# A change to a kernel

A Trainium2 kernel in Tile for eight cores. Each change is traced through the code before it is run; then its result is given, and at the end why.

## The inputs

From the reference program:

~~~python
kernel_name = 'mk_seq_postln_d1_jaxref_r8_56b916'
_drawn_inputs = setup_float32
def setup_float32(seed: int=0):
    np.random.seed(seed)
    _w = jnp.asarray
    def _L0_attn_setup():
        import jax, jax.numpy as jnp
        import numpy as np
        D_MODEL = 256
        N_QUERY = 4
        N_HEAD = 8
        D_HEAD = D_MODEL // (N_QUERY * N_HEAD)
        D_KV = D_HEAD * N_HEAD
        BATCH, SEQ = (2, 256)
        key = jax.random.key(0)
        ks = jax.random.split(key, 5)
        w_scale = 1.0 / np.sqrt(D_MODEL).astype(np.float32)
        x = jax.random.normal(ks[0], (BATCH, SEQ, D_MODEL), jnp.float32)
        Wq = jax.random.normal(ks[1], (D_MODEL, D_MODEL), jnp.float32) * w_scale
        Wk = jax.random.normal(ks[2], (D_KV, D_MODEL), jnp.float32) * w_scale
        Wv = jax.random.normal(ks[3], (D_KV, D_MODEL), jnp.float32) * w_scale
        memory = jax.random.normal(ks[4], (D_KV, D_KV), jnp.float32) * 0.02
        memory_norm = jnp.ones((D_KV, 1), jnp.float32)
        memory_weight = jnp.ones((1,), jnp.float32)
        return dict(x=x, Wq=Wq, Wk=Wk, Wv=Wv, memory=memory, memory_norm=memory_norm, memory_weight=memory_weight)
    _L0_attn_in = _L0_attn_setup()
    def _L0_ffn_setup():
        import jax, jax.numpy as jnp
        import numpy as np
        D_MODEL = 256
        D_EXPERT = 1024
        EPS = 1e-08
        def ternary_quant(w):
            scale = jnp.mean(jnp.abs(w)) + EPS
            q = jnp.clip(jnp.round(w / scale), -1.0, 1.0) * scale
            return w + jax.lax.stop_gradient(q - w)
        key = jax.random.key(0)
        k_x, k_up, k_gate, k_down = jax.random.split(key, 4)
        std_in = 1.0 / np.sqrt(D_MODEL)
        std_exp = 1.0 / np.sqrt(D_EXPERT)
        return {'x': jax.random.normal(k_x, (4, 256, D_MODEL), dtype=jnp.float32), 'W_up': jax.random.normal(k_up, (D_EXPERT, D_MODEL), dtype=jnp.float32) * std_in, 'W_gate': jax.random.normal(k_gate, (D_EXPERT, D_MODEL), dtype=jnp.float32) * std_in, 'W_down': jax.random.normal(k_down, (D_MODEL, D_EXPERT), dtype=jnp.float32) * std_exp}
    _L0_ffn_in = _L0_ffn_setup()
    _d = {'L0_attn_x': _L0_attn_in['x'], 'L0_attn_Wq': _L0_attn_in['Wq'], 'L0_attn_Wk': _L0_attn_in['Wk'], 'L0_attn_Wv': _L0_attn_in['Wv'], 'L0_attn_memory': _L0_attn_in['memory'], 'L0_attn_memory_norm': _L0_attn_in['memory_norm'], 'L0_attn_memory_weight': _L0_attn_in['memory_weight'], 'L0_ffn_W_up': _L0_ffn_in['W_up'], 'L0_ffn_W_gate': _L0_ffn_in['W_gate'], 'L0_ffn_W_down': _L0_ffn_in['W_down']}
    _x0 = _d['L0_attn_x']
    _d['L0_attn_x'] = jax.random.normal(jax.random.fold_in(jax.random.key(0), 1), (2, 1024, 256), dtype=_x0.dtype)
    del _x0
    return _d
def setup_float32(seed=0):
    import zlib
    import numpy as np
    out = dict(_drawn_inputs(seed))
    spreads = {'L0_attn_memory_norm': (1.0, 0.2)}
    factors = {}
    for name, (base, spread) in spreads.items():
        noise = np.random.default_rng([zlib.crc32(name.encode()), seed]).standard_normal(out[name].shape)
        drawn = base * np.exp(spread * noise) if base else spread * noise
        out[name] = jnp.asarray(drawn.astype(out[name].dtype))
    for name, factor in factors.items():
        out[name] = (out[name] * factor).astype(out[name].dtype)
    return out
def setup_inputs():
    return {k: jnp.asarray(v).astype(jnp.bfloat16) for k, v in setup_float32(0).items()}
~~~

## The kernel

This version passes the check below.

~~~python
import concourse.bass as bass
import concourse.tile as tile
from concourse import mybir
from concourse.libnrt import (
    PhysicalAddress,
    get_dma_mask_from_physical,
    logical_to_physical_core_id,
)
from concourse.masks import make_identity
FP32 = mybir.dt.float32
BF16 = mybir.dt.bfloat16
I32 = mybir.dt.int32
ALU = mybir.AluOpType
AF = mybir.ActivationFunctionType
AX = mybir.AxisListType
ENG = mybir.EngineType
NH, NQ, DH, D, T, E = 8, 4, 8, 256, 1024, 1024
SCALE = float(DH) ** -0.5
def input_shard_spec():
    return {"L0_attn_x": ("core_a", None, None)}
def compute(nc, tc, ins, yall, cp, wp, ppool, ps_o, ps_m):
    x = ins["L0_attn_x"]
    wq, wk, wv = ins["L0_attn_Wq"], ins["L0_attn_Wk"], ins["L0_attn_Wv"]
    mem, mnorm, mweight = ins["L0_attn_memory"], ins["L0_attn_memory_norm"], ins["L0_attn_memory_weight"]
    wup, wgate, wdown = ins["L0_ffn_W_up"], ins["L0_ffn_W_gate"], ins["L0_ffn_W_down"]
    V, S, P, G, SP = nc.vector, nc.scalar, nc.tensor, nc.gpsimd, nc.sync
    xs = cp.tile([128, 4, 2, D], BF16, name="xs")
    wqs = cp.tile([128, 2, D], BF16, name="wqs")
    wks = cp.tile([64, D], BF16, name="wks")
    wvs = cp.tile([64, D], BF16, name="wvs")
    mem2b = cp.tile([128, 2, 65], BF16, name="mem2b")
    mw = cp.tile([128, 1], BF16, name="mw")
    ident = cp.tile([128, 128], BF16, name="ident")
    wqp = cp.tile([128, 2, NQ, 2, 128], BF16, name="wqp")
    wkp = cp.tile([128, 2, 2, 128], BF16, name="wkp")
    va = cp.tile([128, 8, NH, DH + 1], BF16, name="va")
    ones = cp.tile([128, 128], FP32, name="ones")
    wut = cp.tile([128, 2, E], BF16, name="wut")
    wgt = cp.tile([128, 2, E], BF16, name="wgt")
    wdt = cp.tile([128, 8, D], BF16, name="wdt")
    S.dma_start(out=wqs[:], in_=wq[:, :].rearrange("(o p) d -> p o d", p=128))
    S.dma_start(out=wks[:], in_=wk[:, :])
    S.preload_act_table(AF.Exp)
    wz = cp.tile([128, 128], BF16, name="wz")
    V.memset(wz[:].bitcast(I32), 0)
    V.memset(wqp[:].bitcast(I32), 0)
    make_identity(nc, ident[:])
    G.memset(wkp[:], 0.0)
    G.dma_start(out=wvs[:], in_=wv[:, :])
    G.memset(va[:, :, :, DH : DH + 1], 1.0)
    G.memset(ones[:], 1.0)
    G.dma_start(out=mw[:], in_=mweight[None, :].to_broadcast([128, 1]))
    mem2 = cp.tile([128, 2, 65], FP32, name="mem2")
    G.memset(mem2b[:], 0.0)
    for o in range(2):
        G.dma_start(out=mem2b[o * 64 : o * 64 + 64, o, 0:64], in_=mem[:, :])
        G.dma_start(out=mem2b[o * 64 : o * 64 + 64, o, 64:65], in_=mnorm[:, :])
    G.tensor_copy(mem2[:], mem2b[:])
    j = SP.partition_id() & 3
    for c in range(4):
        off = ((j + c) & 3) * 256
        SP.dma_start(
            out=xs[:, c, :, :],
            in_=x[0, bass.ds(off, 256), :].rearrange("(t p) d -> p t d", p=128),
        )
    SP.dma_start_transpose(out=wut[:], in_=wup[:, :])
    SP.dma_start_transpose(out=wgt[:], in_=wgate[:, :])
    SP.dma_start_transpose(out=wdt[:], in_=wdown[:, :])
    wvt = cp.tile([128, 2, 64], BF16, name="wvt")
    xt = cp.tile([128, 8, 2, 128], BF16, name="xt")
    kp = cp.tile([128, 2, T], BF16, name="kp")
    qp = cp.tile([128, 2, 2, NQ, 128], BF16, name="qp")
    hpool = tc.tile_pool(name="ps_h", bufs=1, space=bass.MemoryType.PSUM)
    ps_h = hpool.__enter__()
    hb = [ps_h.tile([128, 512], FP32, name="hb%d" % n) for n in range(6)]
    ho = ps_o.tile([128, 512], FP32, name="ho", tag="o")
    wqT = [hb[n][:, 0:128].bitcast(BF16) for n in (0, 1)]
    xT = [hb[n][:, 0:128].bitcast(BF16).rearrange("p (dh t) -> p dh t", dh=2) for n in (2, 3)]
    q0 = [hb[n][:, 0:256] for n in (4, 5)]
    k0 = [hb[n][:, 128:256] for n in (0, 3)]
    wkT = ho[:, 0:64].bitcast(BF16).rearrange("p (dh q) -> p dh q", dh=2)
    hm = ps_m.tile([128, 512], FP32, name="m", tag="m")
    def warm_head(n):
        for _ in range(n):
            P.matmul(hm[:, 0:128], wz[:], wz[:], start=True, stop=True)
    warm_head(19)
    for dh in range(2):
        for o in range(2):
            P.transpose(
                wqT[dh][:, o * 128 : (o + 1) * 128], wqs[:, o, dh * 128 : (dh + 1) * 128], ident[:]
            )
    wqp_v = wqp[:].rearrange("p dh q g (r i) -> p dh (q g r) i", r=4)
    V.tensor_copy(wqp_v[:, 0, :, 0:8], wqT[0].rearrange("p (n i) -> p n i", i=8))
    S.copy(wqp_v[:, 1, :, 0:8], wqT[1].rearrange("p (n i) -> p n i", i=8))
    wqc = cp.tile([128, 2, D], BF16, name="wqc")
    G.tensor_copy(wqc[:].rearrange("p dh (n i) -> p dh n i", i=8), wqp_v[:, :, :, 0:8])
    for dh in range(2):
        P.transpose(wkT[:, dh, :], wks[:, dh * 128 : (dh + 1) * 128], ident[0:64, 0:64])
    V.tensor_copy(
        wkp[:].rearrange("p dh g (r i) -> p (dh g r) i", r=4)[:, :, 0:8],
        wkT.rearrange("p dh (n i) -> p (dh n) i", i=8),
    )
    warm_head(4)
    def x_transpose(dst, c, t):
        for dh in range(2):
            P.transpose(dst[:, dh, :], xs[:, c, t, dh * 128 : (dh + 1) * 128], ident[:])
    def k_proj(dst, g, lo, n):
        for dh in range(2):
            P.matmul(
                dst.rearrange("p (t s) -> p t s", t=n),
                wkp[:, dh, g, :],
                xt[:, lo : lo + n, dh, :],
                start=dh == 0,
                stop=dh == 1,
            )
    def q_proj(dst, g, b, qs=range(NQ)):
        for k, q in enumerate(qs):
            for dh in range(2):
                P.matmul(
                    dst[:, k * 128 : (k + 1) * 128],
                    wqp[:, dh, q, g, :],
                    xt[:, b, dh, :],
                    start=dh == 0,
                    stop=dh == 1,
                )
    def v_proj(dst, c):
        for t in range(2):
            for dh in range(2):
                P.matmul(
                    dst[:, t * 64 : (t + 1) * 64],
                    xt[:, c * 2 + t, dh, :],
                    wvt[:, dh, :],
                    start=dh == 0,
                    stop=dh == 1,
                )
    def v_evac(src, c):
        V.tensor_copy(
            va[:, 2 * c : 2 * c + 2, :, 0:8], src.rearrange("p (t h i) -> p t h i", t=2, h=NH)
        )
    x_transpose(xT[0], 0, 0)
    x_transpose(xT[1], 0, 1)
    S.copy(xt[:, 0], xT[0])
    V.tensor_copy(xt[:, 1], xT[1])
    warm_head(4)
    k_proj(k0[0], 0, 0, 1)
    q_proj(q0[0], 0, 0, (0, 1))
    V.tensor_copy(kp[:, 0, 0:128], k0[0])
    q_proj(q0[1], 0, 0, (2, 3))
    k_proj(k0[1], 0, 1, 1)
    V.tensor_copy(qp[:, 0, 0, 0:2, :], q0[0].rearrange("p (q s) -> p q s", q=2))
    S.copy(qp[:, 0, 0, 2:4, :], q0[1].rearrange("p (q s) -> p q s", q=2))
    V.tensor_copy(kp[:, 0, 128:256], k0[1])
    hpool.__exit__(None, None, None)
    order = [
        (t, h) for c in range(4) for g in range(2) for t in (2 * c, 2 * c + 1) for h in range(4 * g, 4 * g + 4)
    ]
    units = [(0, t, h) for t, h in order]
    units += [(1, t, h) for t in range(8) for h in range(4)]
    left = {4: 0, 5: 0, 6: 0, 7: 0}
    a, b = (4, 5, 7), (4, 5, 6)
    for hs in (a, b, a, b, (5, 6, 7), (4, 6, 7), a, b, a, (6, 7, 6), (7, 6)):
        for h in hs:
            units.append((1, left[h], h))
            left[h] += 1
    groups = [units[u : u + 3] for u in range(0, len(units), 3)]
    NG = len(groups)
    sc, pts, ops = {}, {}, {}
    spool = tc.tile_pool(name="ps_s", bufs=2, space=bass.MemoryType.PSUM, reuse_waits="tile")
    ps_s = spool.__enter__()
    def scores(i):
        sc[i] = ps_s.tile([128, 1536], FP32, name="sps", tag="s")
        for k, (b, t, h) in enumerate(groups[i]):
            g, r = h // 4, h % 4
            P.matmul(
                sc[i][:, k * 512 : (k + 1) * 512],
                kp[32 * r : 32 * r + 32, g, t * 128 : (t + 1) * 128],
                qp[32 * r : 32 * r + 32, g, b, :, :],
                start=True,
                stop=True,
            )
    def expo(i):
        n = len(groups[i]) * 512
        pts[i] = ppool.tile([128, 1536], BF16, name="pt")
        S.activation(pts[i][:, 0:n], sc[i][:, 0:n], AF.Exp, scale=SCALE)
    def pv(i, only=None):
        for k, (b, t, h) in enumerate(groups[i]):
            if only is not None and b != only:
                continue
            first = b not in ops
            if first:
                ops[b] = ps_o.tile([128, 512], FP32, name="ops", tag="o")
            for q in range(NQ):
                o = (h * NQ + q) * (DH + 1)
                P.matmul(
                    ops[b][:, o : o + DH + 1],
                    pts[i][:, k * 512 + q * 128 : k * 512 + (q + 1) * 128],
                    va[:, t, h, :],
                    start=first and q == 0,
                    stop=t == 7,
                    skip_group_check=True,
                )
    scores(0)
    m = ps_m.tile([128, 512], FP32, name="m", tag="m")
    k_proj(m[:, 0:256], 1, 0, 2)
    V.tensor_copy(kp[:, 1, 0:256], m[:, 0:256])
    scores(1)
    for n, pool in ((0, ps_o), (1, ps_m)):
        q1 = pool.tile([128, 512], FP32, name="q1", tag="o" if n == 0 else "m")
        q_proj(q1, 1, 0, (2 * n, 2 * n + 1))
        V.tensor_copy(
            qp[:, 1, 0, 2 * n : 2 * n + 2, :], q1[:, 0:256].rearrange("p (q s) -> p q s", q=2)
        )
    slots = {i: [] for i in range(NG)}
    def xchunk(c, vc, wv_too=False):
        mm = ps_m.tile([128, 512], FP32, name="m", tag="m")
        xTc = mm[:, 0:256].bitcast(BF16).rearrange("p (t dh s) -> p t dh s", t=2, dh=2)
        wvT = mm[:, 384:448].bitcast(BF16).rearrange("p (dh q) -> p dh q", dh=2)
        if vc is not None:
            v_proj(mm[:, 256:384], vc)
        if wv_too:
            for dh in range(2):
                P.transpose(wvT[:, dh, :], wvs[:, dh * 128 : (dh + 1) * 128], ident[0:64, 0:64])
        if c is not None:
            for t in range(2):
                x_transpose(xTc[:, t], c, t)
            V.tensor_copy(xt[:, 2 * c : 2 * c + 2], xTc)
        if wv_too:
            V.tensor_copy(wvt[:], wvT)
        if vc is not None:
            v_evac(mm[:, 256:384], vc)
    def kchunk(c, g, vc=None):
        mm = ps_m.tile([128, 512], FP32, name="m", tag="m")
        if vc is not None:
            v_proj(mm[:, 256:384], vc)
        k_proj(mm[:, 0:256], g, 2 * c, 2)
        if vc is not None:
            v_evac(mm[:, 256:384], vc)
        V.tensor_copy(kp[:, g, c * 256 : (c + 1) * 256], mm[:, 0:256])
    slots[0].append(lambda: xchunk(1, None, True))
    slots[1].append(lambda: kchunk(1, 0, 0))
    slots[2].append(lambda: kchunk(1, 1))
    slots[4].append(lambda: xchunk(2, 1))
    slots[5].append(lambda: kchunk(2, 0))
    slots[6].append(lambda: kchunk(2, 1))
    slots[8].append(lambda: xchunk(3, 2))
    slots[9].append(lambda: kchunk(3, 0))
    slots[10].append(lambda: kchunk(3, 1, 3))
    def qb(g):
        mm = ps_m.tile([128, 512], FP32, name="m", tag="m")
        q_proj(mm, g, 1)
        V.tensor_copy(qp[:, g, 1, :, :], mm[:].rearrange("p (q s) -> p q s", q=NQ))
    slots[12].append(lambda: qb(0))
    slots[14].append(lambda: qb(1))
    sg = cp.tile([128, 2, 256], FP32, name="sg")
    qe = cp.tile([128, 2, 256], FP32, name="qe")
    base = cp.tile([128, 2, D], FP32, name="base")
    wmix = cp.tile([128, 1], FP32, name="wmix")
    wcmp = cp.tile([128, 1], FP32, name="wcmp")
    held = {}
    def qc(o):
        if o == 0:
            held["qc"] = ps_m.tile([128, 512], FP32, name="m", tag="m")
        for dh in range(2):
            P.matmul(
                held["qc"][:, o * 256 : (o + 1) * 256].rearrange("p (t s) -> p t s", t=2),
                wqc[:, dh, o * 128 : (o + 1) * 128],
                xt[:, 0:2, dh, :],
                start=dh == 0,
                stop=dh == 1,
            )
    def elu():
        mm = held["qc"][:].rearrange("p (o s) -> p o s", o=2)
        th = cp.tile([128, 1], FP32, name="th")
        S.activation(th[:], mw[:], AF.Tanh, scale=0.5)
        S.activation(qe[:], mm, AF.Exp)
        V.tensor_scalar(wmix[:], th[:], 0.5, 0.5, ALU.mult, ALU.add)
        V.tensor_scalar(wcmp[:], th[:], -0.5, 0.5, ALU.mult, ALU.add)
        V.tensor_scalar(qe[:], qe[:], 1.0, -1.0, ALU.min, ALU.add)
        V.scalar_tensor_tensor(sg[:], mm, 0.0, qe[:], ALU.max, ALU.add)
    def amem_half(b, o):
        if o == 0:
            held["am"] = ps_m.tile([128, 512], FP32, name="m", tag="m")
        P.matmul(
            held["am"][:, o * 130 : (o + 1) * 130],
            sg[:, o, b * 128 : (b + 1) * 128],
            mem2[:].rearrange("p o f -> p (o f)"),
            start=True,
            stop=True,
        )
    def amem(b):
        amem_half(b, 1)
        av = held["am"][:, 0:260].rearrange("p (q f) -> p q f", q=NQ)
        rd = wp.tile([128, NQ], FP32, name="rd")
        V.reciprocal(rd[:], av[:, :, 64])
        V.tensor_scalar(rd[:], rd[:], wmix[:], None, ALU.mult)
        bv = base[:, b, :].rearrange("p (h q i) -> p q h i", h=NH, q=NQ)
        V.tensor_tensor(
            bv,
            av[:, :, 0:64].rearrange("p q (h i) -> p q h i", h=NH),
            rd[:].unsqueeze(2).unsqueeze(3).to_broadcast([128, NQ, NH, DH]),
            ALU.mult,
        )
        V.tensor_tensor(bv, bv, xs[:, 0, b, :].rearrange("p (q h i) -> p q h i", q=NQ, h=NH), ALU.add)
    slots[16].append(lambda: (qc(0), qc(1)))
    slots[18].append(elu)
    for b in range(2):
        slots[19 + 2 * b].append(lambda b=b: (amem_half(b, 0), amem(b)))
    red = cp.tile([128, 12], FP32, name="red")
    scl = cp.tile([128, 3], FP32, name="scl")
    thr = cp.tile([128, 3], FP32, name="thr")
    nthr = cp.tile([128, 3], FP32, name="nthr")
    hsu = cp.tile([128, 1], FP32, name="hsu")
    call = cp.tile([128, 1], FP32, name="call")
    sgd = cp.tile([128, 1], FP32, name="sgd")
    wts = (wut, wgt, wdt)
    tu = cp.tile([128, 2, E], BF16, name="tu")
    tg = cp.tile([128, 2, E], BF16, name="tg")
    td = cp.tile([128, 8, D], BF16, name="td")
    terns = (tu, tg, td)
    def flat(t):
        return t[:].rearrange("p a b -> p (a b)")
    def abs_piece(k, i):
        V.tensor_reduce(
            red[:, k * 4 + i : k * 4 + i + 1],
            flat(wts[k])[:, i * 512 : (i + 1) * 512],
            AX.X,
            ALU.add,
            apply_absolute_value=True,
        )
    for n, s0 in enumerate((3, 3, 4, 5, 6, 7, 7, 8, 9, 10, 11, 11)):
        slots[s0].append(lambda n=n: abs_piece(n // 4, n % 4))
    def scales():
        mm = ps_m.tile([128, 512], FP32, name="m", tag="m")
        P.matmul(mm[:, 0:12], ones[:], red[:], start=True, stop=True)
        V.tensor_reduce(scl[:], mm[:, 0:12].rearrange("p (k i) -> p k i", k=3), AX.X, ALU.add)
        V.tensor_scalar(scl[:], scl[:], 1.0 / (D * E), 1e-8, ALU.mult, ALU.add)
        V.tensor_scalar(thr[:], scl[:], 0.5, None, ALU.mult)
        V.tensor_scalar(nthr[:], scl[:], -0.5, None, ALU.mult)
        V.tensor_copy(hsu[:], thr[:, 0:1])
        V.tensor_tensor(sgd[:], scl[:, 1:2], scl[:, 2:3], ALU.mult)
        V.tensor_tensor(call[:], sgd[:], hsu[:], ALU.mult)
    def ternary(k, i):
        n = wts[k].shape[1] if k < 2 else 4
        if k < 2:
            w, o = wts[k][:, :, i * 512 : (i + 1) * 512], terns[k][:, :, i * 512 : (i + 1) * 512]
        else:
            w, o = wts[k][:, i * 4 : (i + 1) * 4, :], terns[k][:, i * 4 : (i + 1) * 4, :]
        neg = wp.tile([128, 1024], BF16, name="neg")
        nv = neg[:].rearrange("p (a b) -> p a b", a=n)
        V.tensor_scalar(nv, w, nthr[:, k : k + 1], None, ALU.is_lt)
        V.tensor_scalar(o, w, thr[:, k : k + 1], None, ALU.is_gt)
        V.tensor_tensor(o, o, nv, ALU.subtract)
    slots[15].append(scales)
    for s0, k, i in ((17, 0, 0), (20, 1, 0), (24, 0, 1), (26, 1, 1), (30, 2, 0), (32, 2, 1)):
        slots[s0].append(lambda k=k, i=i: ternary(k, i))
    eps = cp.tile([128, 1], FP32, name="eps")
    G.memset(eps[:], 1e-5)
    def sqrt_act(ag, tag):
        v = wp.tile([128, 1], FP32, name="v" + tag)
        S.activation(v[:], ag[:, 1:2], AF.Sqrt, bias=eps[:])
        return v
    def rstd(ag, r, tag, X=V):
        v = wp.tile([128, 1], FP32, name="v" + tag)
        w = wp.tile([128, 1], FP32, name="w" + tag)
        y0 = wp.tile([128, 1], FP32, name="ya" + tag)
        y1 = wp.tile([128, 1], FP32, name="yb" + tag)
        a0 = wp.tile([128, 1], FP32, name="aa" + tag)
        a1 = wp.tile([128, 1], FP32, name="ab" + tag)
        X.tensor_scalar(v[:], ag[:, 1:2], 1e-5, None, ALU.add)
        X.tensor_scalar(
            y0[:].bitcast(I32), v[:].bitcast(I32), -0.5, float(0x5F3759DF), ALU.mult, ALU.add
        )
        X.tensor_scalar(w[:], v[:], 0.0625, None, ALU.mult)
        X.tensor_scalar(a0[:], y0[:], v[:], y0[:], ALU.mult, ALU.mult)
        X.tensor_scalar(y1[:], a0[:], -3.0, y0[:], ALU.add, ALU.mult)
        X.tensor_scalar(a1[:], y1[:], w[:], y1[:], ALU.mult, ALU.mult)
        X.tensor_scalar(r, a1[:], -0.75, y1[:], ALU.add, ALU.mult)
    rec_all = cp.tile([128, 2, NQ * NH], FP32, name="rec_all")
    zs = cp.tile([128, 2, D], FP32, name="zs")
    ags = cp.tile([128, 2, 2], FP32, name="ags")
    rs = cp.tile([128, 2], FP32, name="rs")
    class Tail:
        def __init__(self, b, silu=False):
            self.t = {}
            self.silu = silu
            self.dps = None
            self.xr = None
            self.z, self.ag2, self.r2 = zs[:, b, :], ags[:, b, :], rs[:, b : b + 1]
            self.rec, self.base, self.y = rec_all[:, b, :], base[:, b, :], yall[:, b, :]
        def norm1_part(self, o, h0=0, h1=NH, st0=0):
            if self.xr is None:
                self.xr = wp.tile([128, D], FP32, name="xr")
                self.st = wp.tile([128, 18], FP32, name="sta")
                self.c = 0
            lo, hi, m = h0 * NQ, h1 * NQ, (h1 - h0) * NQ
            rec = self.rec[:, lo:hi]
            ov = o.rearrange("p (n e) -> p n e", e=DH + 1)[:, lo:hi, :]
            xr = self.xr[:, lo * DH : hi * DH]
            V.reciprocal(rec, ov[:, :, DH])
            V.scalar_tensor_tensor(
                xr.rearrange("p (n i) -> p n i", i=DH),
                ov[:, :, 0:DH],
                wcmp[:],
                rec.unsqueeze(2).to_broadcast([128, m, DH]),
                ALU.mult,
                ALU.mult,
            )
            V.tensor_tensor(xr, xr, self.base[:, lo * DH : hi * DH], ALU.add)
            if st0 is not None:
                xs0 = self.xr[:, st0 * NQ * DH : hi * DH]
                V.bn_stats(self.st[:, 6 * self.c : 6 * self.c + 6], xs0)
                self.c += 1
        def norm1_apply(self, d):
            V.tensor_scalar(
                d.rearrange("p (q h i) -> p h q i", q=NQ, h=NH),
                self.xr[:].rearrange("p (h q i) -> p h q i", q=NQ, h=NH),
                self.ag[:, 0:1],
                self.r[:],
                ALU.subtract,
                ALU.mult,
            )
        def norm1_b(self):
            self.ag = wp.tile([128, 2], FP32, name="aga")
            self.r = wp.tile([128, 1], FP32, name="yca")
            V.bn_aggr(self.ag[:], self.st[:, 0 : 6 * self.c])
            if self.silu:
                v = sqrt_act(self.ag[:], "a")
                V.reciprocal(self.r[:], v[:])
            else:
                rstd(self.ag[:], self.r[:], "a")
            self.x1b = wp.tile([128, D], BF16, name="x1b")
            self.norm1_apply(self.x1b[:])
        def norm1_x(self):
            self.x1 = wp.tile([128, D], FP32, name="x1")
            self.norm1_apply(self.x1[:])
        def trans(self):
            tps = ps_m.tile([128, 512], FP32, name="m", tag="m")
            tv = tps[:, 0:128].bitcast(BF16)
            for dh in range(2):
                P.transpose(
                    tv[:, dh * 128 : (dh + 1) * 128], self.x1b[:, dh * 128 : (dh + 1) * 128], ident[:]
                )
            self.x1t = wp.tile([128, 2, 128], BF16, name="x1t")
            V.tensor_copy(self.x1t[:], tv.rearrange("p (a s) -> p a s", a=2))
            self.hid = wp.tile([128, 8, 128], BF16, name="hid")
            return tps
        def up(self, e0, n):
            f = ps_m.tile([128, 512], FP32, name="m", tag="m")
            u, g = f[:, 0 : n * 128], f[:, 256 : 256 + n * 128]
            self.up_part(tu, e0, n, u)
            self.up_part(tg, e0, n, g)
            self.t[e0] = (u, g)
        def up_part(self, w, e0, n, dst):
            for k in range(n):
                for dh in range(2):
                    P.matmul(
                        dst[:, k * 128 : (k + 1) * 128],
                        w[:, dh, (e0 + k) * 128 : (e0 + k + 1) * 128],
                        self.x1t[:, dh, :],
                        start=dh == 0,
                        stop=dh == 1,
                    )
        def act(self, e0, n=2):
            u, g = self.t[e0]
            t = wp.tile([128, 512], FP32, name="t", bufs=4)
            tv = t[:, 0 : n * 128]
            if self.silu:
                S.activation(tv, u, AF.Silu, scale=scl[:, 0:1])
            else:
                S.activation(tv, u, AF.Tanh, scale=hsu[:])
                V.scalar_tensor_tensor(tv, tv, 1.0, u, ALU.add, ALU.mult)
            V.tensor_tensor(
                self.hid[:, e0 : e0 + n, :].rearrange("p a s -> p (a s)"), tv, g, ALU.mult
            )
        def down(self, ks):
            if 0 in ks and self.dps is None:
                self.dps = ps_m.tile([128, 512], FP32, name="m", tag="m")
            for k in ks:
                P.matmul(
                    self.dps[:, 0:256], self.hid[:, k, :], td[:, k, :], start=k == 0, stop=k == 7
                )
        def norm2_stats(self):
            V.scalar_tensor_tensor(
                self.z, self.dps[:, 0:256], (sgd if self.silu else call)[:], self.x1[:], ALU.mult, ALU.add
            )
            self.st2 = wp.tile([128, 6], FP32, name="stb")
            V.bn_stats(self.st2[:], self.z)
        def norm2_apply(self, X=V):
            X.tensor_scalar(self.y, self.z, self.ag2[:, 0:1], self.r2, ALU.subtract, ALU.mult)
    ta, tb = Tail(0), Tail(1, silu=True)
    def warm(n):
        mm = ps_m.tile([128, 512], FP32, name="m", tag="m")
        for _ in range(n):
            P.matmul(mm[:], tu[:, 0, 0:128], tu[:, 0, 0:512], start=True, stop=True)
    slots[26].append(ta.trans)
    for n in range(4):
        slots[27 + 2 * n].append(lambda n=n: ta.up(2 * n, 2))
        slots[29 + 2 * n].insert(0, lambda n=n: ta.act(2 * n))
    for n in range(3):
        slots[36 + n].append(lambda n=n: ta.down(range(8)[3 * n : 3 * n + 3]))
    slots[38].append(ta.norm2_stats)
    slots[38].append(lambda: V.bn_aggr(ta.ag2, ta.st2[:]))
    def finish_a():
        rstd(ta.ag2, ta.r2, "c", G)
        ta.norm2_apply(G)
    slots[39].append(finish_a)
    ok = cp.tile([128, 2 * NQ * NH], FP32, name="ok")
    flags = cp.tile([1, 2], I32, name="flags")
    cnt = cp.tile([1, 2], FP32, name="cnt")
    def safe_rows(b):
        n = NQ * NH
        low = wp.tile([128, NQ * NH], FP32, name="low")
        o = ok[:, b * n : (b + 1) * n]
        G.tensor_scalar(low[:], rec_all[:, b, :], 1e20, None, ALU.is_le)
        G.tensor_scalar(o, rec_all[:, b, :], 1e-20, None, ALU.is_ge)
        G.tensor_tensor(o, o, low[:], ALU.mult)
        G.tensor_reduce(cnt[0:1, b : b + 1], o, AX.XYZWC, ALU.add)
        if b == 1:
            G.tensor_tensor(cnt[0:1, 1:2], cnt[0:1, 0:1], cnt[0:1, 1:2], ALU.add)
        G.tensor_copy(flags[0:1, b : b + 1], cnt[0:1, b : b + 1])
    yield
    for i in range(NG):
        expo(i)
        if i == NG - 3:
            pv(i - 1)
            pv(i)
        if i + 2 < NG:
            scores(i + 2)
        for f in slots[i]:
            f()
        if 2 <= i <= 16:
            pv(i - 2)
        if i == 22:
            pv(21, only=0)
            ta.norm1_part(ops[0][:, 0:288])
            ta.norm1_b()
            ta.norm1_x()
            safe_rows(0)
        elif 16 <= i < NG - 3:
            if i == 23:
                pv(21, only=1)
            pv(i - 1)
        if i == 36:
            tb.norm1_part(ops[1][:, 0:288], 0, 4)
        if i == NG - 3:
            tb.norm1_part(ops[1][:, 0:288], 4, 6, 4)
            yield nc.values_load(flags[0:1, 0:1], engines=(ENG.Pool,), min_val=0, max_val=4096)
        if i > NG - 3:
            pv(i)
    def recompute(ps_f):
        kf = cp.tile([8, NH, T], BF16, name="kf")
        qf = cp.tile([8, NH, 2, NQ * 128], BF16, name="qf")
        kv = kf[:].rearrange("p (g r) t -> p g r t", g=2)
        qv = qf[:].rearrange("p (g r) b s -> p g r b s", g=2)
        for r in range(4):
            rows = slice(32 * r, 32 * r + 8)
            SP.dma_start(out=kv[:, :, r, :], in_=kp[rows, :, :])
            SP.dma_start(out=qv[:, :, r, :, :], in_=qp[rows].rearrange("p g b q s -> p g b (q s)"))
        kfl = kf[:].rearrange("p h t -> p (h t)")
        qfl = qf[:].rearrange("p h b s -> p (h b s)")
        vfl = va[:].rearrange("p t h e -> p t (h e)")
        with tc.For_i(0, 2) as b:
            osb = cp.tile([128, NQ * NH * (DH + 1)], FP32, name="osb")
            with tc.For_i(0, NH) as h:
                for q in range(NQ):
                    sp = ps_f.tile([128, 1024], FP32, name="sp")
                    for n in range(2):
                        P.matmul(
                            sp[:, n * 512 : (n + 1) * 512],
                            qfl[:, bass.ds(h * 1024 + b * 512 + q * 128, 128)],
                            kfl[:, bass.ds(h * 1024 + n * 512, 512)],
                            start=True,
                            stop=True,
                        )
                    mx = wp.tile([128, 1], FP32, name="fmx")
                    V.tensor_reduce(mx[:], sp[:], AX.X, ALU.max)
                    V.tensor_scalar(mx[:], mx[:], -SCALE, None, ALU.mult)
                    pr = wp.tile([128, 1024], BF16, name="fpr")
                    S.activation(pr[:], sp[:], AF.Exp, scale=SCALE, bias=mx[:])
                    tp = ps_f.tile([128, 1024], BF16, name="tp")
                    for t in range(8):
                        ts = slice(t * 128, (t + 1) * 128)
                        P.transpose(tp[:, ts], pr[:, ts], ident[:])
                    pT = wp.tile([128, 1024], BF16, name="fpT")
                    V.tensor_copy(pT[:], tp[:])
                    po = ps_f.tile([128, 512], FP32, name="po")
                    for t in range(8):
                        P.matmul(
                            po[:, 0 : DH + 1],
                            pT[:, t * 128 : (t + 1) * 128],
                            vfl[:, t, bass.ds(h * (DH + 1), DH + 1)],
                            start=t == 0,
                            stop=t == 7,
                        )
                    V.tensor_copy(
                        osb[:, bass.ds(h * NQ * (DH + 1) + q * (DH + 1), DH + 1)], po[:, 0 : DH + 1]
                    )
            tl = Tail(0)
            tl.base = base[:].rearrange("p b d -> p (b d)")[:, bass.ds(b * D, D)]
            tl.y = yall[:].rearrange("p b d -> p (b d)")[:, bass.ds(b * D, D)]
            tl.z = zs[:].rearrange("p b d -> p (b d)")[:, bass.ds(b * D, D)]
            tl.ag2 = ags[:].rearrange("p b d -> p (b d)")[:, bass.ds(b * 2, 2)]
            tl.r2 = rs[:, bass.ds(b, 1)]
            tl.norm1_part(osb[:])
            tl.norm1_b()
            tl.norm1_x()
            tl.trans()
            for e0 in range(0, 8, 2):
                tl.up(e0, 2)
                tl.act(e0)
            tl.down(range(8))
            tl.norm2_stats()
            V.bn_aggr(tl.ag2, tl.st2[:])
            rstd(tl.ag2, tl.r2, "b")
            tl.norm2_apply()
        V.memset(tb.dps[:, 0:256], 0.0)
        V.tensor_copy(tb.x1[:], zs[:, 1, :])
    spool.__exit__(None, None, None)
    S.preload_act_table_set("sqrt_and_others")
    tb.norm1_part(ops[1][:, 0:288], 6, 8, 6)
    safe_rows(1)
    tb.norm1_b()
    S.preload_act_table_set("silu_and_others")
    warm(6)
    tpool = tc.tile_pool(name="ps_t", bufs=1, space=bass.MemoryType.PSUM, reuse_waits="tile")
    ps_t = tpool.__enter__()
    tb.trans()
    tb.norm1_x()
    tb.dps = ps_o.tile([128, 512], FP32, name="fo", tag="o")
    f = [ps_t.tile([128, 512], FP32, name="f%d" % n) for n in range(6)]
    for k, (e0, n) in enumerate(((0, 2), (2, 4), (6, 2))):
        tb.up_part(tu, e0, n, f[2 * k])
        if k == 1:
            tb.up_part(tg, 0, 2, f[1])
    tb.up_part(tg, 2, 4, f[3])
    tb.up_part(tg, 6, 2, f[5])
    for k, (e0, n) in enumerate(((0, 2), (2, 4), (6, 2))):
        tb.t[e0] = (f[2 * k][:, 0 : n * 128], f[2 * k + 1][:, 0 : n * 128])
        tb.act(e0, n)
        tb.down(range(e0, e0 + n))
    tpool.__exit__(None, None, None)
    nok = nc.values_load(flags[0:1, 1:2], min_val=0, max_val=8192)
    with tc.If(nok < 8192, preferred_fallthrough_block=False):
        with tc.tile_pool(name="ps_f", bufs=1, space=bass.MemoryType.PSUM) as ps_f:
            recompute(ps_f)
    S.preload_act_table_set("sqrt_and_others")
    tb.norm2_stats()
    V.bn_aggr(tb.ag2, tb.st2[:])
    V.reciprocal(tb.r2, sqrt_act(tb.ag2, "b")[:])
    tb.norm2_apply()
def kernel(tc, ins, outs):
    nc = tc.nc
    out = outs[0]
    with (
        tc.tile_pool(name="const", bufs=1) as cp,
        tc.tile_pool(name="work", bufs=2) as wp,
        tc.tile_pool(name="pp", bufs=5) as ppool,
        tc.tile_pool(name="ps_o", bufs=1, space=bass.MemoryType.PSUM) as ps_o,
        tc.tile_pool(name="ps_m", bufs=1, space=bass.MemoryType.PSUM) as ps_m,
    ):
        recv = cp.tile([128, 2, 8, D], BF16, name="recv")
        yall = cp.tile([128, 2, D], BF16, name="yall")
        out_v = out[:, :, :].flatten_outer_dims().rearrange("(r b p) d -> p b r d", b=2, p=128)
        with (
            tc.manual_schedule(engines={ENG.PE, ENG.Activation, ENG.DVE, ENG.Pool, ENG.SP}),
        ):
            stages = compute(nc, tc, ins, yall, cp, wp, ppool, ps_o, ps_m)
            next(stages)
            with tc.collective(replica_groups=[list(range(8))], shared_outs=[recv[:]], sems=2) as cc:
                nok0 = next(stages)
                gather(tc, cc, 0, nok0, nc, out_v, recv, yall)
                for _ in stages:
                    pass
                gather(tc, cc, 1, nok0, nc, out_v, recv, yall)
def gather(tc, cc, b, nok0, nc, out_v, recv, yall):
    for arm in tc.SwitchCoreId([ENG.Pool, ENG.SP] + ([ENG.Activation] if b else [])):
        node = arm.pa.node_id
        rank = arm.logical % 8
        root = logical_to_physical_core_id(arm.logical - rank, node, trn_type="TRN2")
        if rank == 0:
            if b == 0:
                cc.wait_entry_barrier(synchronizes=[recv[:]])
            else:
                for bb in (1, 0):
                    nc.scalar.dma_start(out=out_v[:, bb, 0, :], in_=yall[:, bb, :])
            total = 0
            for rr in range(1, 8):
                src = logical_to_physical_core_id(arm.logical + rr, node, trn_type="TRN2")
                total += bin(get_dma_mask_from_physical(src, root)).count("1")
            cc.wait_inc(cc.sems[b], total, acquire=[recv[:, b]])
            nc.sync.dma_start(out=out_v[:, b, 1:8, :], in_=recv[:, b, 1:8, :])
        else:
            me = arm.pa.phys
            pa = PhysicalAddress.from_phys(root, node_id=node)
            def send(bb):
                cc.remote_dma(
                    recv[:, bb, rank, :],
                    yall[:, bb, :],
                    remote_sem=cc.sems[bb],
                    pid=pa.pnc,
                    routing_id=pa.rid,
                    dma_engine_mask=get_dma_mask_from_physical(me, root),
                )
            if b == 0:
                with tc.If(nok0 >= 4096):
                    send(0)
                cc.rebase()
            else:
                send(1)
                with tc.If(nok0 < 4096):
                    send(0)
~~~

## The check

Each version is built for the chip and then run in the instruction-level simulator with its race detector on. The run must end, and the outputs must be finite and agree with the reference within bounds. A version can fail by a data race, a semaphore race, a deadlock, NaN or inf, wrong values, a read of memory that it has not written, or a refusal by the build. The simulator fills memory that was never written with NaN and refuses most reads of bytes that still belong to an earlier tile. Tile gives a tile its slot at its first write; tiles of one tag take their slots in the order in which the code first writes them, while other ready work may be reordered; a deadlock over slots is found when the kernel is built. The race detector takes semaphore waits and drains, with what follows from them, as order. Queue order serves between TensorE's matmuls and transposes, except in the row-tile case below; on another engine it does not order a compute instruction's write after an earlier compute instruction's read, whatever the distance. It also counts as data races, when nothing orders them, two engines on one PSUM bank and 32-partition quadrant, reads included; two matmuls from different row tiles of one tiling mode into one bank and quadrant; and two Pool instructions in which different Q7 cores both read or both write the same 16 partitions, the cores being counted from each operand's start partition. A wait on an engine's compute instruction covers its earlier compute instructions. Most reads of SBUF or PSUM bytes last written under another tensor's name are refused, padding included.

## Change 1, to the kernel above

~~~diff
--- before.py
+++ after.py
@@ -301,10 +301,10 @@
             ALU.mult,
         )
         V.tensor_tensor(bv, bv, xs[:, 0, b, :].rearrange("p (q h i) -> p q h i", q=NQ, h=NH), ALU.add)
-    slots[16].append(lambda: (qc(0), qc(1)))
-    slots[18].append(elu)
+    slots[15].append(lambda: (qc(0), qc(1)))
+    slots[17].append(elu)
     for b in range(2):
-        slots[19 + 2 * b].append(lambda b=b: (amem_half(b, 0), amem(b)))
+        slots[18 + 2 * b].append(lambda b=b: (amem_half(b, 0), amem(b)))
     red = cp.tile([128, 12], FP32, name="red")
     scl = cp.tile([128, 3], FP32, name="scl")
     thr = cp.tile([128, 3], FP32, name="thr")
@@ -350,8 +350,8 @@
         V.tensor_scalar(nv, w, nthr[:, k : k + 1], None, ALU.is_lt)
         V.tensor_scalar(o, w, thr[:, k : k + 1], None, ALU.is_gt)
         V.tensor_tensor(o, o, nv, ALU.subtract)
-    slots[15].append(scales)
-    for s0, k, i in ((17, 0, 0), (20, 1, 0), (24, 0, 1), (26, 1, 1), (30, 2, 0), (32, 2, 1)):
+    slots[13].append(scales)
+    for s0, k, i in ((15, 0, 0), (17, 1, 0), (25, 0, 1), (27, 1, 1), (29, 2, 0), (31, 2, 1)):
         slots[s0].append(lambda k=k, i=i: ternary(k, i))
     eps = cp.tile([128, 1], FP32, name="eps")
     G.memset(eps[:], 1e-5)
@@ -492,32 +492,32 @@
         mm = ps_m.tile([128, 512], FP32, name="m", tag="m")
         for _ in range(n):
             P.matmul(mm[:], tu[:, 0, 0:128], tu[:, 0, 0:512], start=True, stop=True)
-    slots[26].append(ta.trans)
+    slots[25].insert(0, ta.trans)
     for n in range(4):
-        slots[27 + 2 * n].append(lambda n=n: ta.up(2 * n, 2))
-        slots[29 + 2 * n].insert(0, lambda n=n: ta.act(2 * n))
+        slots[26 + 2 * n].append(lambda n=n: ta.up(2 * n, 2))
+        slots[28 + 2 * n].insert(0, lambda n=n: ta.act(2 * n))
     for n in range(3):
-        slots[36 + n].append(lambda n=n: ta.down(range(8)[3 * n : 3 * n + 3]))
-    slots[38].append(ta.norm2_stats)
-    slots[38].append(lambda: V.bn_aggr(ta.ag2, ta.st2[:]))
+        slots[35 + n].append(lambda n=n: ta.down(range(8)[3 * n : 3 * n + 3]))
+    slots[37].append(ta.norm2_stats)
+    slots[37].append(lambda: V.bn_aggr(ta.ag2, ta.st2[:]))
     def finish_a():
         rstd(ta.ag2, ta.r2, "c", G)
         ta.norm2_apply(G)
-    slots[39].append(finish_a)
+    slots[38].append(finish_a)
     ok = cp.tile([128, 2 * NQ * NH], FP32, name="ok")
     flags = cp.tile([1, 2], I32, name="flags")
-    cnt = cp.tile([1, 2], FP32, name="cnt")
-    def safe_rows(b):
+    cnt = cp.tile([1, 1], FP32, name="cnt")
+    def safe_rows(b, X):
         n = NQ * NH
         low = wp.tile([128, NQ * NH], FP32, name="low")
         o = ok[:, b * n : (b + 1) * n]
-        G.tensor_scalar(low[:], rec_all[:, b, :], 1e20, None, ALU.is_le)
-        G.tensor_scalar(o, rec_all[:, b, :], 1e-20, None, ALU.is_ge)
-        G.tensor_tensor(o, o, low[:], ALU.mult)
-        G.tensor_reduce(cnt[0:1, b : b + 1], o, AX.XYZWC, ALU.add)
-        if b == 1:
-            G.tensor_tensor(cnt[0:1, 1:2], cnt[0:1, 0:1], cnt[0:1, 1:2], ALU.add)
-        G.tensor_copy(flags[0:1, b : b + 1], cnt[0:1, b : b + 1])
+        X.tensor_scalar(low[:], rec_all[:, b, :], 1e20, None, ALU.is_le)
+        X.tensor_scalar(o, rec_all[:, b, :], 1e-20, None, ALU.is_ge)
+        X.tensor_tensor(o, o, low[:], ALU.mult)
+    def count0():
+        safe_rows(0, G)
+        G.tensor_reduce(cnt[:], ok[:, 0 : NQ * NH], AX.XYZWC, ALU.add)
+        G.tensor_copy(flags[0:1, 0:1], cnt[:])
     yield
     for i in range(NG):
         expo(i)
@@ -535,7 +535,7 @@
             ta.norm1_part(ops[0][:, 0:288])
             ta.norm1_b()
             ta.norm1_x()
-            safe_rows(0)
+            count0()
         elif 16 <= i < NG - 3:
             if i == 23:
                 pv(21, only=1)
@@ -618,26 +618,31 @@
     spool.__exit__(None, None, None)
     S.preload_act_table_set("sqrt_and_others")
     tb.norm1_part(ops[1][:, 0:288], 6, 8, 6)
-    safe_rows(1)
     tb.norm1_b()
     S.preload_act_table_set("silu_and_others")
-    warm(6)
+    warm(5)
     tpool = tc.tile_pool(name="ps_t", bufs=1, space=bass.MemoryType.PSUM, reuse_waits="tile")
     ps_t = tpool.__enter__()
     tb.trans()
     tb.norm1_x()
+    safe_rows(1, V)
     tb.dps = ps_o.tile([128, 512], FP32, name="fo", tag="o")
     f = [ps_t.tile([128, 512], FP32, name="f%d" % n) for n in range(6)]
     for k, (e0, n) in enumerate(((0, 2), (2, 4), (6, 2))):
         tb.up_part(tu, e0, n, f[2 * k])
         if k == 1:
             tb.up_part(tg, 0, 2, f[1])
+            ns = ps_m.tile([128, 512], FP32, name="m", tag="m")
+            P.matmul(ns[0:1, 0:64], ones[:, 0:1], ok[:], start=True, stop=True)
     tb.up_part(tg, 2, 4, f[3])
     tb.up_part(tg, 6, 2, f[5])
     for k, (e0, n) in enumerate(((0, 2), (2, 4), (6, 2))):
         tb.t[e0] = (f[2 * k][:, 0 : n * 128], f[2 * k + 1][:, 0 : n * 128])
         tb.act(e0, n)
         tb.down(range(e0, e0 + n))
+        if k == 0:
+            with nc.allow_low_precision(reason="integer counts, exact"):
+                V.tensor_reduce(flags[0:1, 1:2], ns[0:1, 0:64], AX.X, ALU.add)
     tpool.__exit__(None, None, None)
     nok = nc.values_load(flags[0:1, 1:2], min_val=0, max_val=8192)
     with tc.If(nok < 8192, preferred_fallthrough_block=False):
~~~

### Trace

1. The diff, hunk by hunk.
 - `qc` moves from slot 16 to 15, `elu` from 18 to 17, the `amem` pairs from 19/21 to 18/20. They touch tag "m" of `ps_m`, `sg`, `qe`, `base`, `wmix` and `wcmp`.
 - `scales` moves from 15 to 13. `ternary` moves to 15, 17, 25, 27, 29, 31, touching `tu`, `tg`, `td`, `neg`.
 - `ta.trans` moves to the front of slot 25. `up` goes to 26..32, `act` to 28..34, `down` to 35..37, the second norm's statistics to 37, `finish_a` to 38.
 - `cnt` becomes [1, 1]. `safe_rows` takes an engine and ends at `ok`. `count0` does the Pool count into `flags[0:1, 0:1]`.
 - In the tail: `warm(5)`; `safe_rows(1, V)` after `norm1_x`; a new tile `ns` (tag "m"); an fp32 matmul of `ones` and `ok`; a Vector reduce into `flags[0:1, 1:2]`.

2. Loop size. There are 64 units for b = 0, then 32 with h 0..3, then ten triples and a pair (32). That makes 128 units and NG = 43, so NG - 3 = 40. Group 21 holds unit 63 (b = 0) and units 64 and 65 (b = 1), hence `pv(21, only=0)` at i = 22.

3. Tag "m" has one slot. Does any tile begin while an earlier one still has later uses? The sequence is: slot 10 `kchunk`, 12 `qb(0)`, 13 `scales`, 14 `qb(1)`, 15 `qc`, 17 `elu` (last read of `held["qc"]`), 18 `am`, 20 `am`, 25 `tps`, 26 `f`. `qc` is held across 15..17. Slot 15 after it has only `ternary(0,0)`, which takes no PSUM, and slot 16 is now empty. In slot 17 `elu` was appended before `ternary(1,0)`. `scores` uses tag "s" and `pv` uses tag "o". No "m" tile falls in the gap.

4. `up`/`act` on the same slot. The loop for n = 0 appends `up(0)` to slot 26 and inserts `act(0)` into 28; n = 1 appends `up(2)` to 28. Slot 28 is therefore [act(0), up(2)], so the old `f` is read before the new `f` is written. Slots 30 and 32 behave likewise, and 34 has `act(6)` alone. `down` opens `dps` at 35. At 37 `down(6,7)` was appended before `norm2_stats`, and `bn_aggr` follows. The next "m" tile is that of `warm(5)`, after the loop. The chain closes without a cycle.

5. Are the ternary weights ready for `up`? `ternary(0,0)` at 15 and `ternary(1,0)` at 17 fill columns 0..511, needed by `up(0)` at 26 and `up(2)` at 28. The second halves come at 25 and 27; `up(4)` at 30 reads 512..767. `td` is written at 29 and 31, and `down` starts at 35. All writes precede their readers in code order, where Tile records the dependences.

6. Does `scales` at 13 see all of `red`? The pieces sit at slots 3,3,4,5,6,7,7,8,9,10,11,11, twelve of them, and the last is at 11. All twelve columns are written before `P.matmul(mm[:, 0:12], ones[:], red[:], ...)`. `thr` and `nthr` then exist before slot 15.

7. `elu` and `amem`. `qc` reads `wqc` and `xt[:, 0:2]`, made in the head. `sg` is written at 17 and read at 18 and 20. `wmix` at 17 precedes `amem`; `wcmp` precedes i = 22; `base[:, 0]` at 18 precedes the `ta.norm1_part` at 22, and `base[:, 1]` at 20 precedes 36. Does the new Activation work block PE? `th` and `qe` need only `mw` and the `qc` matmuls, which PE issues at 15 behind scores already fed. No loop arises.

8. `ta.trans` at 25. `x1b` is written by `norm1_b` at i = 22, three trips earlier. Vector has the copy to `x1t` ahead of `ternary(0,1)`, so PE's `up(0)` at 26 waits only for that copy. Activation runs `expo(28)` before `act(0)`; PE issued `up(0)` at 26 before `scores(29)`, so Activation waits for nothing behind itself. `pts` has five slots and `pv` trails by at most two groups.

9. Pool. `count0` at 22 does the comparisons, `G.tensor_reduce(cnt[:], ok[:, 0 : NQ * NH], ...)` and a copy of one element, with shapes [1,1] to [1,1]. `finish_a` at 38 is before the yield at i = 40, so `yall[:, 0, :]` is traced before the `send(0)` that reads it. `cnt` has no other reader left: the old sum of `cnt[0:1, 0:1]` and `cnt[0:1, 1:2]` was removed with its consumer.

10. `safe_rows(1, V)`. `rec_all[:, 1, :]` is filled by three `norm1_part` calls: h 0..4 at i = 36, 4..6 at i = 40, and 6..8 after the loop. These cover 32 columns, all before the call. `low` has two slots under its tag, and only two such tiles are made. The in-place `X.tensor_tensor(o, o, low[:], ALU.mult)` has both inputs starting at partition 0, so the different-quadrant hang in the Trainium skill's Vector engine page does not apply. Vector read-after-write needs a semaphore, which Tile produces.

11. The new matmul: `P.matmul(ns[0:1, 0:64], ones[:, 0:1], ok[:], start=True, stop=True)`. The stationary operand is fp32 [128, 1] and the moving one fp32 [128, 64]; both are in SBUF, and the output is 256 bytes in one bank on one partition. `ones` was set by Pool at the start. `ok[:]` covers columns 0..31 from Pool and 32..63 from Vector, under the one name, so every byte was written. `start=True` clears the bits, so old partials are not added.

12. Slot for `ns`. The previous "m" tile is `tps`; its reader is the Vector copy into `x1t` in `trans`. Vector order is that copy, `norm1_x`, `safe_rows(1)`, then act work. PE waits for `ok` before `ns`, and none of those Vector instructions up to `safe_rows(1)` waits on a PE instruction after `ns`. The `act(0)` products need `f[0]` and `f[1]`, both issued before `ns`. Does something take the slot before its read? The remaining up parts go to `f[3]`, `f[5]`, and `down` to `fo` of `ps_o`. The next "m" user is `tl.trans()` in `recompute`, after the reduce. No cycle and no bank sharing: `ps_o` 1 + `ps_m` 1 + `ps_t` 6 = 8 banks, so `ns` has its bank alone.

13. The reduce `V.tensor_reduce(flags[0:1, 1:2], ns[0:1, 0:64], AX.X, ALU.add)`. One PSUM input on Vector is legal, and the int32 output goes to SBUF, so the 4-byte PSUM write rule is not in play. Each column is at most 128 and the sum at most 64 × 128 = 8192, below 2^24, hence exact in fp32 internals. A builder's check of integer accumulation is met by `with nc.allow_low_precision(...)`; the body of that helper is not printed, but its use is the plain one.

14. Value and readers. Formerly flag 1 was count 0 plus count 1; now it is the sum over all 64 columns, the same number. `values_load(flags[0:1, 1:2], ...)` follows the write in code and needs a Vector wait in place of a Pool wait. The early Pool load reads bytes 0..3, Vector writes bytes 4..7: no overlap. On good inputs nok = 8192 and the fallback is skipped. If it runs, `tl.rec` rewrites `rec_all[:, 0, :]`, last read by `count0`, and Tile tracks that.

15. `warm(5)` only drops one matmul whose result is never read; the tile is still first written before `tps`, on the same engine.

16. Weighing. No fault was found. The riskiest new access is the Vector read of `ns` on the one-slot "m" tag; it closes because the reduce stands in the k = 0 trip and no "m" tile starts between the matmul and it. The remaining doubt is the builder's acceptance of the int32 reduction, covered by the low-precision context. The forecast is a pass.

Verdict before the run: it passes the check (chance of passing: 88 in 100).

### Result

The version passed the check.

## Why change 1 passed

A near version deadlocked:

~~~text
concourse.bass_interp.DeadlockException: Deadlock detected!
Tile m_661 (needed by I-662, InstMatmult from kernel.py::334) is waiting for a slot of tag 'm' (without tag= or offset=, a tile's tag is its name) of pool 'ps_m' (bufs=1); all of that tag's slots are held by m_638.
If the tiles on a line above must be live at the same time, raise bufs= for their tag or give some of them another tag.
Core 0, ins I-663, InstTensorReduce from kernel.py::335 deadlocked waiting for instruction I-662, InstMatmult from kernel.py::334 to complete in instruction I-663
[cut]
~~~

From that version to this one:

~~~diff
--- before.py
+++ after.py
@@ -351,6 +351,6 @@
         V.tensor_scalar(o, w, thr[:, k : k + 1], None, ALU.is_gt)
         V.tensor_tensor(o, o, nv, ALU.subtract)
-    slots[16].append(scales)
-    for s0, k, i in ((17, 0, 0), (19, 1, 0), (25, 0, 1), (27, 1, 1), (29, 2, 0), (31, 2, 1)):
+    slots[13].append(scales)
+    for s0, k, i in ((15, 0, 0), (17, 1, 0), (25, 0, 1), (27, 1, 1), (29, 2, 0), (31, 2, 1)):
         slots[s0].append(lambda k=k, i=i: ternary(k, i))
     eps = cp.tile([128, 1], FP32, name="eps")
~~~

The "m" tag of `ps_m` has one slot, and the place where it could most easily have broken is the stretch in which one tile keeps it. `held["qc"]` is written by `slots[15].append(lambda: (qc(0), qc(1)))` and last read in `slots[17].append(elu)`. Any new "m" tile written in between waits for that last read.

`scales` takes such a tile: `mm = ps_m.tile([128, 512], FP32, name="m", tag="m")`. In this version `slots[13].append(scales)` puts its matmul and its reduce before `qc`, between `qb(0)` in slot 12 and `qb(1)` in 14. Slot 16 is empty, and slots 15 and 17 add only `ternary`, which takes no PSUM.

The near version had `slots[16].append(scales)`, inside the stretch. Its message fits: m_661, needed by InstMatmult I-662, waits for the slot that m_638 holds, and InstTensorReduce I-663 waits for I-662. Counted back from the diff's line 351, lines 334 and 335 are the matmul and first reduce of `scales`; the "m" tile written just before it is that of `qc`, so m_638 is the `qc` tile. Vector, in code order under `tc.manual_schedule`, cannot reach `elu` past that reduce, so the slot is never freed.

The rule, that a tile waits for a slot of its tag while all of that tag's slots are held, comes from the message; the order of the calls comes from the code.

On a chip. No chip run of this version is shown, and a pass in the simulator leaves that open.

The trace in hindsight. The forecast was right. Step 3 decided it: it listed every "m" tile from slot 10 to 26, saw `held["qc"]` keep the slot over 15..17, and found slot 16 empty. One step is false in a detail: step 12 sends the up parts that remain after `ns` to `f[3]` and `f[5]`, but the k = 2 trip also writes `f[4]` after it. That tile is in `ps_t`, so the slot of `ns` is untouched and the conclusion stands. Recounted: 128 units, NG = 43, eight PSUM banks in the tail, at most 8192 in the count.

Step 16 ranked the read of `ns` as the riskiest access; the near version's run points to the stretch of step 3 instead. Step 13 rested on a guess, since the body of `nc.allow_low_precision` is not printed; the pass settles that the builder accepts the int32 reduce. It says nothing about how the fallback of step 14 runs, if that arm was not taken.

To carry over. When a change moves work between slots of a hand-ordered kernel, list the tiles of each one-slot tag in code order, and check that none is first written between another's write and its last read.
